# A change to a kernel

A Trainium2 kernel in raw Bass. Each change is traced through the code before it is run; then its result is given, and at the end why.

## The inputs

The reference program's inputs, by name, type and shape:

~~~text
x: float32 [6250, 32]
src: int32 [200000]
dst: int32 [200000]
edge_attr_3: float32 [200000, 3]
edge_attr_32: float32 [200000, 32]
L0_gnn_W: float32 [512, 32]
L0_gnn_b: float32 [32]
L1_gnn_w: float32 [4, 32, 32]
L1_gnn_fc_w: float32 [1, 64]
L1_gnn_fc_b: float32 [1]
L1_gnn_bias: float32 [32]
L2_gnn_W1a: float32 [32, 128]
L2_gnn_b1a: float32 [128]
L2_gnn_W2a: float32 [128, 32]
L2_gnn_b2a: float32 [32]
L2_gnn_W1b: float32 [32, 128]
L2_gnn_b1b: float32 [128]
L2_gnn_W2b: float32 [128, 32]
L2_gnn_b2b: float32 [32]
L3_gnn_lin0_w: float32 [32, 32]
L3_gnn_lin0_b: float32 [32]
L3_gnn_en1_w: float32 [128, 32]
L3_gnn_en1_b: float32 [128]
L3_gnn_en2_w: float32 [1024, 128]
L3_gnn_en2_b: float32 [1024]
L3_gnn_conv_bias: float32 [32]
L3_gnn_gru_wih: float32 [96, 32]
L3_gnn_gru_whh: float32 [96, 32]
L3_gnn_gru_bih: float32 [96]
L3_gnn_gru_bhh: float32 [96]
~~~

## The kernel

This version passes the check below. Parts that the changes do not touch are left out, as marked.

~~~python
import concourse.bass as bass
from concourse import mybir
from contextlib import ExitStack
F32 = mybir.dt.float32
I32 = mybir.dt.int32
ALU = mybir.AluOpType
ACT = mybir.ActivationFunctionType
AXX = mybir.AxisListType.X
P = 128
D = 32
ROW = 40
W_SRC, W_DST, W_SLO, W_DLO, W_A3, W_A32 = 0, 1, 2, 3, 4, 7
NY = 16
HEADS = 4
EH = 128
STEPS = 6
U = 4
Q = 4
class Kit:
    pass
class Steps:
    def __init__(self, engine, sem, base=0):
        self.engine, self.sem, self.base, self.n = engine, sem, base, 0
    def __call__(self, instruction):
        self.n += 1
        instruction.then_inc(self.sem, 1)
        self.engine.wait_ge(self.sem, self.base + self.n)
    def turn(self, i, each):
        return Steps(self.engine, self.sem, self.base + self.n + i * each)
    def skip(self, count):
        self.n += count
def shapes(n_nodes, n_edges):
    k = Kit()
# ... lines 34 to 45 left out
    k.TURNS = k.NT // body
# ... lines 47 to 56 left out
def spread(vector, parts=P):
    return vector.rearrange("(a f) -> a f", a=1).to_broadcast([parts, vector.shape[0]])
def column(vector):
    return vector.rearrange("(p a) -> p a", a=1)
def zero_psum(k, flat, banks, done):
    for b in range(banks):
        last = k.nc.tensor.matmul(flat[:, b * 512:(b + 1) * 512], k.zeros[:, 0:P], k.zeros[:, :],
                                  start=True, stop=True)
    last.then_inc(done, 1)
def layernorm_relu(k, step, x, h, big, small, squares_summed, scaled):
    v = k.nc.vector
    wide = [P, k.NB, D]
# ... lines 69 to 73 left out
    v.tensor_scalar(small[:, 1, :], small[:, 1, :], 1.0 / D, 1e-5, ALU.mult, ALU.add).then_inc(squares_summed, 1)
    step.engine.wait_ge(scaled, 1)
# ... lines 76 to 78 left out
def layernorm_root(k, act, small, squares_summed, scaled):
    act.wait_ge(squares_summed, 1)
    k.nc.scalar.activation(small[:, 1, :], small[:, 1, :], ACT.Sqrt).then_inc(scaled, 1)
def load_and_prepare(k, a):
    nc = k.nc
    with ExitStack() as ctx:
        sb = lambda n, s, d=F32: ctx.enter_context(nc.sbuf_tensor(n, s, d))
        sem = semaphores(k, ctx)
# ... lines 87 to 99 left out
        x_cleared, loaded, consts = sem("x_cleared"), sem("loaded"), sem("consts")
        pad_made, padded, turned, steps = sem("pad_made"), sem("padded"), sem("turned"), sem("prep_steps")
        squares_summed, scaled = sem("squares_summed0"), sem("scaled0")
# ... lines 103 to 105 left out
        def _(sp):
            def load(out, in_):
                sp.dma_start(out, in_).then_inc(loaded, 16)
# ... lines 109 to 161 left out
        def _(pe):
            pe.wait_ge(consts, 5)
            pe.wait_ge(loaded, 16 * n_loads[0])
# ... lines 165 to 170 left out
            flip(tp[0:D, 3, 0:D], lin_rows[:, :], k.ident[0:D, 0:D]).then_inc(turned, 1)
        @block.vector
        def _(dve):
# ... lines 174 to 177 left out
            dve.wait_ge(loaded, 16 * n_loads[0])
# ... lines 179 to 186 left out
            dve.wait_ge(turned, 1)
# ... lines 188 to 196 left out
def place_edges(k, a):
    nc = k.nc
    T1 = k.TC + 1
    with ExitStack() as ctx:
        sb = lambda n, s, d=F32: ctx.enter_context(nc.sbuf_tensor(n, s, d))
        sem = semaphores(k, ctx)
# ... lines 203 to 210 left out
        tiles = sb("tiles", [P, 2, k.NB])
        last = sb("last", [P, 2, k.NB])
# ... lines 213 to 217 left out
        sums = ctx.enter_context(nc.psum_tensor("count_sums", [P, 2, 2, P], F32))
        loaded, cleared, counted, summed = sem("keys_in"), sem("keys_cleared"), sem("counted"), sem("summed")
        steps, numbered, table, tabled = sem("place_steps"), sem("numbered"), sem("table"), sem("tabled")
        block = ctx.enter_context(nc.Block())
        @block.sync
        def _(sp):
            sp.wait_ge(cleared, 1)
            for s, name in enumerate(("src", "dst")):
                sp.dma_start(keys[:, s, 0:k.TC], a[name][0:k.TC * P].rearrange("(p t) -> p t", p=P)).then_inc(loaded, 16)
                sp.dma_start(keys[0:k.REM, s, k.TC:T1], column(a[name][k.TC * P:k.E])).then_inc(loaded, 16)
# ... lines 228 to 246 left out
        def _(dve):
# ... lines 248 to 267 left out
            for s in range(2):
# ... lines 269 to 276 left out
                wide = [P, k.BC, k.NB]
# ... lines 278 to 300 left out
def sort_edges(k, a):
    nc = k.nc
    C = 11
    turns = k.TC // (2 * C)
    assert turns * 2 * C == k.TC
    with ExitStack() as ctx:
        sb = lambda n, s, d=F32: ctx.enter_context(nc.sbuf_tensor(n, s, d))
        sem = semaphores(k, ctx)
        attr3 = sb("attr3", [P, k.TC + 1, 3])
        rows = [sb(f"rows{h}", [P, C, ROW]) for h in range(2)]
        to = [sb(f"to{h}", [P, 2, C], I32) for h in range(2)]
        loaded = sem("attr3_in")
        attr_in = [sem(f"attr32_in{h}") for h in range(2)]
        packed, free, put, cleared = sem("packed"), sem("rows_free"), sem("placed"), sem("rows_cleared")
# ... lines 315 to 373 left out
def read_sorted(k):
    nc = k.nc
    C = k.NT // Q // Q
    with ExitStack() as ctx:
        sb = lambda n, s, d=F32: ctx.enter_context(nc.sbuf_tensor(n, s, d))
        sem = semaphores(k, ctx)
# ... lines 380 to 387 left out
        used, steps, made, stored = sem("sorted_used"), sem("read_steps"), sem("harm_made"), sem("harm_stored")
        n = k.NT // C
        view = [k.edges[s].rearrange("(p t) w -> p t w", p=P) for s in range(2)]
        K = 8
# ... lines 392 to 410 left out
        def _(dve):
# ... lines 412 to 414 left out
            with dve.Fori(0, n // 2) as i:
                for h in range(2):
                    c = 2 * i + h
                    step = Steps(dve, steps, c * K)
                    at = bass.ds(c * C, C)
# ... lines 420 to 466 left out
def project_nodes(k, name, src, rhs, width, sinks, sink, finish=None, store=None):
    nc, G = k.nc, k.G
    with ExitStack() as ctx:
        sb = lambda n, s, d=F32: ctx.enter_context(nc.sbuf_tensor(f"{name}_{n}", s, d))
        pb = lambda n, s: ctx.enter_context(nc.psum_tensor(f"{name}_{n}", s, F32))
        sem = semaphores(k, ctx, f"{name}_")
        group, flat = sb("group", [P, G, D]), sb("flat", [D, G * P])
        turned_ps, product = pb("turned_ps", [D, 1024]), pb("product", [P, 512])
        copied, turned, flattened = sem("copied"), sem("turned"), sem("flattened")
        multiplied, sunk, steps, stored = sem("multiplied"), sem("sunk"), sem("steps"), sem("stored")
# ... lines 477 to 525 left out
def harmonic_table(k):
    nc, G = k.nc, k.G
    with ExitStack() as ctx:
        sb = lambda n, s, d=F32: ctx.enter_context(nc.sbuf_tensor(n, s, d))
        sem = semaphores(k, ctx)
        group, flat, wide = sb("t0_group", [P, G, D]), sb("t0_flat", [D, G * P]), sb("t0_wide", [P, 2, G, NY * D])
        turned_ps = ctx.enter_context(nc.psum_tensor("t0_turned", [D, 1024], F32))
        product = ctx.enter_context(nc.psum_tensor("t0_product", [P, 6, 512], F32))
        copied, turned, flattened = sem("t0_copied"), sem("t0_turned_s"), sem("t0_flattened")
        multiplied, taken, stored = sem("t0_multiplied"), sem("t0_taken"), sem("t0_stored")
# ... lines 536 to 577 left out
def gather(k, pool, s, c, q, free, copied, started, index, table, into, landed, before=0):
# ... lines 579 to 588 left out
        last = k.nc.scalar.activation(hot[:, u, :], k.iota[:, :], ACT.Abs, bias=k.neglo[s][:, bass.ds(c * U + u, 1)])
# ... lines 590 to 592 left out
def blocks_of(k, engine, s, c):
    return [engine.value_load(k.tile_block[0:1, s, bass.ds(c * U + (U + u), 1)], min_val=0, max_val=k.NB - 1)
            for u in range(U)]
def harmonic_layer(k):
    nc, s = k.nc, 1
    with ExitStack() as ctx:
        sb = lambda n, sh, d=F32: ctx.enter_context(nc.sbuf_tensor(n, sh, d))
        pb = lambda n, sh: ctx.enter_context(nc.psum_tensor(n, sh, F32))
        sem = semaphores(k, ctx)
        index = [sb(f"h_index{q}", [P, U], I32) for q in range(Q)]
        got = [sb(f"h_got{q}", [P, U, NY * D]) for q in range(Q)]
        harm = [sb(f"h_harm{q}", [P, U, NY]) for q in range(Q)]
        attr = [sb(f"h_attr{q}", [P, U, D]) for q in range(Q)]
        hot = [sb(f"h_hot{q}", [P, U, P]) for q in range(Q)]
        msg = [sb(f"h_msg{q}", [P, U, D]) for q in range(Q)]
        hidden = [sb(f"h_hidden{q}", [P, U * P]) for q in range(Q)]
        turned = [sb(f"h_turned{q}", [D, U * P]) for q in range(2)]
        product = [sb(f"h_product{h}", [P, U, NY * D]) for h in range(2)]
        big, small = sb("ln_big1", [P, k.NB, D]), sb("ln_small1", [P, 2, k.NB])
        sums = pb("h_sums", [P, 2048])
        turned_ps = [pb(f"h_turned_ps{h}", [D, U * P]) for h in range(2)]
        hidden_ps = [pb(f"h_hidden_ps{h}", [P, U * P]) for h in range(2)]
        free, copied, started = sem("h_free"), sem("h_copied"), sem("h_started")
        landed, base = k.landed, k.landed_base
        loaded = [sem(f"h_loaded{q}") for q in range(Q)]
        stored = [sem(f"h_stored{q}") for q in range(Q)]
        near, made, flipped, flat = sem("h_near"), sem("h_made"), sem("h_flipped"), sem("h_flat")
        hidden_done, hidden_made, multiplied, msg_made = sem("h_hid_done"), sem("h_hid_made"), sem("h_multiplied"), sem("h_msg_made")
        steps, squares_summed, scaled = sem("h_steps"), sem("squares_summed1"), sem("scaled1")
# ... lines 622 to 624 left out
        def _(sp):
            with sp.Fori(0, k.TURNS) as i:
                for q in range(Q):
# ... lines 628 to 630 left out
                    sp.dma_start(attr[q][:, :, :], rows[:, bass.ds(c * U, U), W_A32:W_A32 + D]).then_inc(loaded[q], 16)
# ... lines 632 to 637 left out
        def _(act):
            for q in range(Q):
                act.sem_inc(stored[q], 16)
            with act.Fori(0, k.TURNS) as i:
                for q in range(Q):
# ... lines 643 to 646 left out
                    nc.scalar.activation(turned[q % 2][:, :], turned_ps[q % 2][:, :], ACT.Copy).then_inc(flat, 1)
                    act.wait_ge(near, c + 1)
                    one_hot_of(k, hot[q]).then_inc(made, 1)
# ... lines 650 to 653 left out
                    act.dma_start(k.hid_dram[:, bass.ds(c * (U * P), U * P)], hidden[q][:, :]).then_inc(stored[q], 16)
            for q in range(Q):
                act.wait_ge(stored[q], 16 * (k.TURNS + 1))
            layernorm_root(k, act, small, squares_summed, scaled)
        @block.tensor
        def _(pe):
            pe.sem_inc(free, Q)
            zero_psum(k, sums, 4, steps)
            with pe.Fori(0, k.TURNS) as i:
                for q in range(Q):
                    c = i * Q + q
                    at = blocks_of(k, pe, s, c)
                    pe.wait_ge(loaded[q], 32 * i + 32)
# ... lines 667 to 669 left out
                    pe.wait_ge(flat, c + 1)
                    nc.tensor.matmul(hidden_ps[q % 2][:, :], k.en1[:, :], turned[q % 2][:, :], start=True, stop=True).then_inc(hidden_done, 1)
                    pe.wait_ge(made, c + 1)
                    pe.wait_ge(msg_made, c + 3)
# ... lines 674 to 678 left out
        def _(dve):
            v = nc.vector
            dve.sem_inc(msg_made, 2)
            with dve.Fori(0, k.TURNS) as i:
                for q in range(Q):
                    c = i * Q + q
                    dve.wait_ge(msg_made, c + 1)
                    dve.wait_ge(landed[q], i * (16 * U) + (base + 16 * U))
                    dve.wait_ge(loaded[q], 32 * i + 32)
# ... lines 688 to 691 left out
                    last.then_inc(multiplied, 1)
                    dve.wait_ge(multiplied, c + 1)
                    v.tensor_reduce(msg[q][:, :, :].rearrange("p u o -> p (u o)"),
                                    product[q % 2][:, :, :].rearrange("p u (o j) -> p (u o) j", j=NY), AXX, ALU.add).then_inc(msg_made, 1)
            dve.wait_ge(free, k.TURNS * Q + Q)
# ... lines 697 to 701 left out
def attention_tables(k):
    nc = k.nc
    with ExitStack() as ctx:
        sb = lambda n, s, d=F32: ctx.enter_context(nc.sbuf_tensor(n, s, d))
        sem = semaphores(k, ctx)
# ... lines 707 to 711 left out
        steps, ready, turned, reduced, spread_s, stored = (sem(f"at_{n}") for n in ("steps", "ready", "turned", "reduced", "spread", "stored"))
# ... lines 713 to 715 left out
        def _(dve):
# ... lines 717 to 721 left out
            v.tensor_reduce(least[:, 0:1], moved[:, :, :].rearrange("p b h -> p (b h)"), AXX, ALU.min).then_inc(ready, 1)
            dve.wait_ge(turned, 1)
            v.tensor_reduce(row[:, 0:1], ps[0:1, 0:P], AXX, ALU.min).then_inc(reduced, 1)
# ... lines 725 to 730 left out
        def _(pe):
            pe.wait_ge(ready, 1)
            nc.tensor.transpose(ps[0:1, 0:P], least[:, 0:1], k.ident[:, :]).then_inc(turned, 1)
# ... lines 734 to 741 left out
def attention_maxima(k):
    nc, s = k.nc, 0
    with ExitStack() as ctx:
        sb = lambda n, sh, d=F32: ctx.enter_context(nc.sbuf_tensor(n, sh, d))
        sem = semaphores(k, ctx)
        index = [sb(f"m_index{q}", [P, U], I32) for q in range(Q)]
        got = [sb(f"m_got{q}", [P, U, HEADS]) for q in range(Q)]
        hot = [sb(f"m_hot{q}", [P, U, P]) for q in range(Q)]
# ... lines 750 to 752 left out
        free, copied, started = sem("m_free"), sem("m_copied"), sem("m_started")
        landed, base = k.landed, k.landed_base
        near, made, diag_made, spread_s, taken, kept = (sem(f"m_{n}") for n in ("near", "made", "diag_made", "spread", "taken", "kept"))
# ... lines 756 to 762 left out
        def _(act):
            with act.Fori(0, k.TURNS) as i:
                for q in range(Q):
# ... lines 766 to 768 left out
                    act.wait_ge(near, c + 1)
                    one_hot_of(k, hot[q]).then_inc(made, 1)
        @block.tensor
        def _(pe):
            pe.sem_inc(free, Q)
            with pe.Fori(0, k.TURNS) as i:
                for q in range(Q):
                    c = i * Q + q
                    pe.wait_ge(made, c + 1)
# ... lines 778 to 784 left out
        def _(dve):
            v = nc.vector
            def keep(i, q, half):
                c = i * Q + q
                dve.wait_ge(free, c + 1 + Q)
                v.tensor_reduce(best[half][:, :], spread_ps[half][:, :, :].rearrange("p u (h e) -> p (u h) e", h=HEADS),
                                AXX, ALU.max).then_inc(taken, 1)
                at = blocks_of(k, dve, s, c)
                dve.wait_ge(taken, c + 3)
                for u in range(U):
                    to = k.most[:, bass.ds(at[u], 1), :].rearrange("p a h -> p (a h)")
                    v.tensor_tensor(to, to, best[half][:, u * HEADS:(u + 1) * HEADS], ALU.max).then_inc(kept, 1)
                    dve.wait_ge(kept, c * U + (u + 1))
            def spread_out(i, q, half):
                dve.wait_ge(landed[q], i * (16 * U) + (base + 16 * U))
                wide = [P, U * HEADS, P]
                v.tensor_tensor(diag[half][:, :, :, :].rearrange("p u h e -> p (u h) e"),
                                k.ident[:, :].unsqueeze(1).to_broadcast(wide),
                                got[q][:, :, :].rearrange("p u h -> p (u h)").unsqueeze(2).to_broadcast(wide),
                                ALU.mult).then_inc(diag_made, 1)
            dve.sem_inc(taken, 2)
            with dve.Fori(0, k.TURNS) as i:
# ... lines 807 to 812 left out
    k.landed_base += 1 * k.TURNS * 16 * U
def attention_scores(k):
    nc = k.nc
    with ExitStack() as ctx:
        steps = semaphores(k, ctx)("own_steps")
# ... lines 818 to 820 left out
        def _(dve):
            v = nc.vector
            step = Steps(dve, steps)
            wide = [P, k.NB, HEADS]
            step(v.tensor_scalar(k.own[:, :, 0:HEADS], k.scores[:, :, 0:HEADS], k.fcb[:, 0:1], None, ALU.add))
            step(v.tensor_scalar(own_t[:, :, :], k.most[:, :, :], k.least[:, 0:1], None, ALU.subtract))
            step(v.tensor_tensor(own_t[:, :, :], own_t[:, :, :], k.own[:, :, 0:HEADS], ALU.add))
            step(v.scalar_tensor_tensor(k.own[:, :, HEADS:2 * HEADS], own_t[:, :, :], 0.2, own_t[:, :, :], ALU.mult, ALU.max))
            step(v.memset(k.pooled[:, :, :], 0.0))
def attention_layer(k):
    nc, s, W = k.nc, 0, HEADS * D + HEADS
    with ExitStack() as ctx:
        sb = lambda n, sh, d=F32: ctx.enter_context(nc.sbuf_tensor(n, sh, d))
        pb = lambda n, sh: ctx.enter_context(nc.psum_tensor(n, sh, F32))
        sem = semaphores(k, ctx)
        index = [sb(f"a_index{q}", [P, U], I32) for q in range(Q)]
        got = [sb(f"a_got{q}", [P, U, D + HEADS]) for q in range(Q)]
        hot = [sb(f"a_hot{q}", [P, U, P]) for q in range(Q)]
        cold = [sb(f"a_cold{h}", [P, U, P]) for h in range(2)]
        score = sb("a_score", [P, 2, U, HEADS])
        load = [sb(f"a_load{q}", [P, U, W]) for q in range(Q)]
        turned_ps = [pb(f"a_turned_ps{h}", [P, U * P]) for h in range(2)]
        own_ps = [pb(f"a_own_ps{h}", [P, 512]) for h in range(2)]
# ... lines 844 to 850 stand in the diff
        @block.gpsimd
        def _(pool):
            with pool.Fori(0, k.TURNS) as i:
                for q in range(Q):
# ... lines 855 to 860 stand in the diff
                    act.wait_ge(free, c + 1)
                    one_hot_away(k, s, c, hot[q], near)
                    act.wait_ge(near, c + 1)
# ... lines 864 to 873 stand in the diff
                for q in range(Q):
                    c = i * Q + q
                    pe.wait_ge(made, c + 1)
                    for u in range(U):
                        last = nc.tensor.transpose(turned_ps[q % 2][:, u * P:(u + 1) * P], hot[q][:, u, :], k.ident[:, :])
                    last.then_inc(turned, 1)
                    at = blocks_of(k, pe, s, c)
                    pe.wait_ge(flat, c + 1)
                    for u in range(U):
# ... lines 883 to 922 stand in the diff
    with ExitStack() as ctx:
        sb = lambda n, s, d=F32: ctx.enter_context(nc.sbuf_tensor(n, s, d))
        sem = semaphores(k, ctx)
        share = sb("o_share", [P, k.NB, HEADS])
        group, flat = sb("o_group", [P, G, P]), sb("o_flat", [P, G * P])
        big, small = sb("ln_big2", [P, k.NB, D]), sb("ln_small2", [P, 2, k.NB])
        turned_ps = ctx.enter_context(nc.psum_tensor("o_turned", [P, 1024], F32))
        product = ctx.enter_context(nc.psum_tensor("o_product", [P, 512], F32))
        ready, turned, flattened, multiplied, steps = (sem(f"o_{n}") for n in ("ready", "turned_s", "flattened", "multiplied", "steps"))
        squares_summed, scaled = sem("squares_summed2"), sem("scaled2")
        K = G + 2
        block = ctx.enter_context(nc.Block())
        @block.vector
        def _(dve):
            v = nc.vector
            step = Steps(dve, steps)
            step(v.tensor_scalar(share[:, :, :], k.pooled[:, :, HEADS * D:HEADS * D + HEADS], 1e-30, float(HEADS), ALU.max, ALU.mult))
            step(v.reciprocal(share[:, :, :], share[:, :, :]))
            with dve.Fori(0, k.NG) as g:
                turn = step.turn(g, K)
                for j in range(G):
                    wide = [P, HEADS, D]
                    turn(v.tensor_tensor(group[:, j, :].rearrange("p (h f) -> p h f", h=HEADS),
                                         k.pooled[:, bass.ds(g * G + j, 1), 0:HEADS * D].rearrange("p a (h f) -> p (a h) f", h=HEADS),
                                         share[:, bass.ds(g * G + j, 1), :].rearrange("p a h -> p (a h)").unsqueeze(2).to_broadcast(wide), ALU.mult))
                dve.sem_inc(ready, 1)
                dve.wait_ge(multiplied, g + 1)
                x = k.X[:, bass.ds(g * G, G), :]
                turn(v.tensor_tensor(x, x, product[:, 0:G * D].rearrange("p (j f) -> p j f", f=D), ALU.add))
                turn(v.tensor_tensor(x, x, k.b1[:, :].unsqueeze(1).to_broadcast([P, G, D]), ALU.add))
                assert turn.n == K
            step.skip(K * k.NG)
            layernorm_relu(k, step, k.X, k.H, big, small, squares_summed, scaled)
        @block.tensor
        def _(pe):
            with pe.Fori(0, k.NG) as g:
# ... lines 959 to 961 left out
                last.then_inc(turned, 1)
                pe.wait_ge(flattened, g + 1)
                for j in range(G):
                    last = nc.tensor.matmul(product[:, j * D:(j + 1) * D], flat[:, j * P:(j + 1) * P], k.w1[:, :], start=True, stop=True)
                last.then_inc(multiplied, 1)
        @block.scalar
        def _(act):
            with act.Fori(0, k.NG) as g:
                act.wait_ge(turned, g + 1)
                nc.scalar.activation(flat[:, :], turned_ps[:, 0:G * P], ACT.Copy).then_inc(flattened, 1)
            layernorm_root(k, act, small, squares_summed, scaled)
def node_networks(k):
    nc, G = k.nc, k.G
    half = G * P // 2
    with ExitStack() as ctx:
        sb = lambda n, s, d=F32: ctx.enter_context(nc.sbuf_tensor(n, s, d))
        sem = semaphores(k, ctx)
        group, flat = sb("n_group", [P, G, D]), sb("n_flat", [D, G * P])
        inner = sb("n_inner", [P, 2, G * P])
        second = sb("n_second", [P, k.NB, D])
        turned_ps = ctx.enter_context(nc.psum_tensor("n_turned", [D, 1024], F32))
        inner_ps = ctx.enter_context(nc.psum_tensor("n_inner_ps", [P, 2, 2, 512], F32))
        outer_ps = ctx.enter_context(nc.psum_tensor("n_outer_ps", [P, 2, 256], F32))
        copied, turned, flattened, first_done, first_made, second_done, steps, stored = (
            sem(f"n_{n}") for n in ("copied", "turned_s", "flattened", "first_done", "first_made", "second_done", "steps", "stored"))
        block = ctx.enter_context(nc.Block())
        @block.gpsimd
        def _(pool):
            with pool.Fori(0, k.NG) as g:
                pool.wait_ge(turned, g + 1)
                nc.gpsimd.tensor_copy(group[:, :, :], k.H[:, bass.ds(g * G, G), :]).then_inc(copied, 1)
        @block.tensor
        def _(pe):
            pe.sem_inc(turned, 1)
            pe.sem_inc(steps, 2)
            with pe.Fori(0, k.NG) as g:
# ... lines 998 to 1000 left out
                last.then_inc(turned, 1)
# ... lines 1002 to 1008 left out
                pe.wait_ge(steps, 2 * g + 2)
# ... lines 1010 to 1015 left out
        def _(act):
            with act.Fori(0, k.NG) as g:
                act.wait_ge(turned, g + 2)
                nc.scalar.activation(flat[:, :], turned_ps[:, 0:G * P], ACT.Copy).then_inc(flattened, 1)
# ... lines 1020 to 1025 left out
        def _(dve):
            with dve.Fori(0, k.NG) as g:
                dve.wait_ge(second_done, g + 1)
                for n, to in enumerate((k.first, second)):
                    nc.vector.tensor_tensor(to[:, bass.ds(g * G, G), :], outer_ps[:, n, 0:G * D].rearrange("p (j f) -> p j f", f=D),
                                            k.b2out[:, n, :].unsqueeze(1).to_broadcast([P, G, D]), ALU.add).then_inc(steps, 1)
        @block.sync
        def _(sp):
            sp.wait_ge(steps, 2 * k.NG + 2)
            sp.dma_start(rows_of(k.second_table), second[:, :, :]).then_inc(stored, 16)
            sp.wait_ge(stored, 16)
def gating_layer(k):
    nc, W = k.nc, 2 * D
    with ExitStack() as ctx:
        sb = lambda n, sh, d=F32: ctx.enter_context(nc.sbuf_tensor(n, sh, d))
        sem = semaphores(k, ctx)
        index = [sb(f"g_index{q}", [P, U], I32) for q in range(Q)]
        got = [sb(f"g_got{q}", [P, U, D]) for q in range(Q)]
        attr = [sb(f"g_attr{q}", [P, U, D]) for q in range(Q)]
        hot = [sb(f"g_hot{q}", [P, U, P]) for q in range(Q)]
        load = [sb(f"g_load{q}", [P, U, W]) for q in range(Q)]
# ... lines 1047 to 1049 left out
        sums = ctx.enter_context(nc.psum_tensor("g_sums", [P, banks * 512], F32))
        free, copied, started = sem("g_free"), sem("g_copied"), sem("g_started")
        landed, base = k.landed, k.landed_base
        loaded = [sem(f"g_loaded{q}") for q in range(Q)]
        near, made, squashed, gated_s, steps = (sem(f"g_{n}") for n in ("near", "made", "squashed", "gated_s", "steps"))
        norms = [(sem(f"squares_summed{n}"), sem(f"scaled{n}")) for n in (3, 4)]
        chunks = k.TURNS * Q
        block = ctx.enter_context(nc.Block())
        @block.sync
        def _(sp):
            for s in range(2):
                rows = k.edges[s].rearrange("(p t) w -> p t w", p=P)
                with sp.Fori(0, k.TURNS) as i:
                    for q in range(Q):
                        c = i * Q + q
                        sp.wait_ge(free, c + (s * chunks + 1))
                        sp.dma_start(attr[q][:, :, :], rows[:, bass.ds(c * U, U), W_A32:W_A32 + D]).then_inc(loaded[q], 16)
# ... lines 1067 to 1073 left out
        def _(act):
            for s in range(2):
                with act.Fori(0, k.TURNS) as i:
                    for q in range(Q):
                        c = i * Q + q
                        act.wait_ge(free, c + (s * chunks + 1))
                        one_hot_away(k, s, c, hot[q], near)
                        act.wait_ge(loaded[q], i * 16 + (s * k.TURNS + 1) * 16)
                        nc.scalar.activation(load[q][:, :, 0:D], attr[q][:, :, :], ACT.Sigmoid).then_inc(squashed, 1)
                        act.wait_ge(near, c + (s * chunks + 1))
                        one_hot_of(k, hot[q]).then_inc(made, 1)
            for squares_summed, scaled in norms:
                layernorm_root(k, act, small, squares_summed, scaled)
        @block.tensor
        def _(pe):
            pe.sem_inc(free, Q)
            zero_psum(k, sums, banks, steps)
            for s in range(2):
                with pe.Fori(0, k.TURNS) as i:
                    for q in range(Q):
                        c = i * Q + q
                        at = blocks_of(k, pe, s, c)
                        pe.wait_ge(made, c + (s * chunks + 1))
                        pe.wait_ge(gated_s, c + (s * chunks + 1))
                        for u in range(U):
                            last = nc.tensor.matmul(sums[:, bass.ds(at[u] * W, W)], hot[q][:, u, :], load[q][:, u, :],
                                                    start=False, stop=True, skip_group_check=True)
                        last.then_inc(free, 1)
        @block.vector
        def _(dve):
            v = nc.vector
            for s in range(2):
                with dve.Fori(0, k.TURNS) as i:
                    for q in range(Q):
                        c = i * Q + q
                        dve.wait_ge(landed[q], i * (16 * U) + (base + (s * k.TURNS + 1) * 16 * U))
                        dve.wait_ge(squashed, c + (s * chunks + 1))
                        v.tensor_tensor(load[q][:, :, D:W], load[q][:, :, 0:D], got[q][:, :, :], ALU.mult).then_inc(gated_s, 1)
            dve.wait_ge(free, 2 * chunks + Q)
            step = Steps(dve, steps, 1)
            total = sums[:, 0:k.NB * W].rearrange("p (b t f) -> p b t f", t=2, f=D)
            step(v.tensor_scalar(quotient[:, :, :], total[:, :, 0, :], 1e-7, None, ALU.add))
            step(v.reciprocal(quotient[:, :, :], quotient[:, :, :]))
            step(v.tensor_tensor(quotient[:, :, :], quotient[:, :, :], total[:, :, 1, :], ALU.mult))
# ... lines 1118 to 1120 left out
            step(v.tensor_tensor(k.X[:, :, :], k.X[:, :, :], gated[:, :, :], ALU.add))
            layernorm_relu(k, step, k.X, k.H, big, small, *norms[1])
    k.landed_base += 2 * k.TURNS * 16 * U
def edge_conditioned_layer(k, out):
    nc, s, G = k.nc, 1, k.G
    chunks, tiles = k.TURNS * Q, k.TURNS * Q * U
    W = 2 * D
    with ExitStack() as ctx:
        sb = lambda n, sh, d=F32: ctx.enter_context(nc.sbuf_tensor(n, sh, d))
        sem = semaphores(k, ctx)
        index = [sb(f"e_index{q}", [P, U], I32) for q in range(Q)]
        got = [sb(f"e_got{q}", [P, U, W]) for q in range(Q)]
# ... lines 1133 to 1139 stand in the diff
        gates, fresh = sb("e_gates", [P, G, 4 * D]), sb("e_fresh", [P, G, D])
        edge_w = [ctx.enter_context(nc.psum_tensor(f"e_w{h}", [P, D * D], F32)) for h in range(2)]
        sums = ctx.enter_context(nc.psum_tensor("e_sums", [P, 2048], F32))
# ... lines 1143 to 1149 stand in the diff
        passed = sem("e_passed")
        cleared, cleared_ps = sem("e_cleared"), sem("e_cleared_ps")
        RK = 7
        block = ctx.enter_context(nc.Block())
        n_out = out.shape[0]
        @block.sync
        def _(sp):
            with sp.Fori(0, STEPS) as r:
                sp.wait_ge(t_taken, (r + 1) * (k.NG + 1))
                sp.dma_start(rows_of(k.round_table), table[:, :, :]).then_inc(t_stored, 16)
                with sp.Fori(0, k.TURNS) as i:
                    for q in range(Q):
                        c = i * Q + q
                        sp.wait_ge(free, r * (chunks + 1) + c + 2)
                        sp.dma_start(hidden[q][:, :, :].rearrange("p u e -> p (u e)"),
                                     k.hid_dram[:, bass.ds(c * (U * P), U * P)]).then_inc(loaded[q], 16)
            sp.wait_ge(cleared, 2)
# ... lines 1167 to 1170 left out
        def _(pool):
            g_ = nc.gpsimd
            with pool.Fori(0, STEPS) as r:
                pool.wait_ge(free, r * (chunks + 1) + Q)
                pool.sem_inc(passed, 1)
                g_.memset(hot[Q - 1][:, :, :], 0.0).then_inc(blank, 1)
                with pool.Fori(0, k.NG) as g:
# ... lines 1178 to 1180 left out
                    g_.tensor_copy(group[:, :, :], k.H[:, bass.ds(g * G, G), :]).then_inc(t_copied, 1)
                pool.wait_ge(t_stored, r * 16 + 16)
                pool.sem_inc(passed, 1)
                with pool.Fori(0, k.TURNS) as i:
                    for q in range(Q):
                        c = i * Q + q
                        pool.wait_ge(free, r * (chunks + 1) + c + 2)
                        g_.tensor_copy(index[q][:, :], k.other[s][:, bass.ds(c * U, U)]).then_inc(copied, 1)
                        pool.wait_ge(copied, r * chunks + c + 1)
                        pool.sem_inc(started, 1)
                        for u in range(U):
                            g_.indirect_dma_start(got[q][:, u, :], None, k.round_table,
                                                  bass.IndirectOffsetOnAxis(ap=index[q][:, u:u + 1], axis=0)).then_inc(landed[q], 16)
        @block.scalar
# ... lines 1195 to 1200 stand in the diff
                    act.wait_ge(t_turned, n + 2)
                    a_.activation(flat[:, :], edge_w[0][0:D, 0:G * P], ACT.Copy).then_inc(t_flat, 1)
                with act.Fori(0, k.TURNS) as i:
                    for q in range(Q):
                        c = i * Q + q
                        act.wait_ge(free, r * (chunks + 1) + c + 2)
# ... lines 1207 to 1212 stand in the diff
                    a_.activation(both_flat[:, :], edge_w[0][0:W, 0:G * P], ACT.Copy).then_inc(r_flat, 1)
                    act.wait_ge(r_gated, n + 1)
                    a_.activation(gates[:, :, 0:2 * D], gates[:, :, 0:2 * D], ACT.Sigmoid).then_inc(r_squashed, 1)
                    act.wait_ge(r_fresh, n + 1)
                    a_.activation(fresh[:, :, :], fresh[:, :, :], ACT.Tanh).then_inc(r_tanh, 1)
        @block.tensor
# ... lines 1219 to 1227 stand in the diff
                with pe.Fori(0, k.NG) as g:
                    n = r * k.NG + g
                    pe.wait_ge(t_copied, n + 1)
                    for j in range(G):
                        last = t_.transpose(edge_w[0][0:D, j * P:(j + 1) * P], group[:, j, :], k.ident[:, :])
                    last.then_inc(t_turned, 1)
                    pe.wait_ge(t_flat, n + 1)
                    pe.wait_ge(t_taken, r * (k.NG + 1) + g + 1)
                    for j in range(G):
                        last = t_.matmul(edge_w[1][:, j * D:(j + 1) * D], flat[:, j * P:(j + 1) * P], k.en2_b[:, :], start=True, stop=True)
                    last.then_inc(t_done, 1)
                zero_psum(k, sums, 4, cleared_ps)
                pe.wait_ge(blank, r + 1)
                pe.wait_ge(t_taken, (r + 1) * (k.NG + 1))
                pe.sem_inc(passed, 1)
                with pe.Fori(0, k.TURNS) as i:
                    for q in range(Q):
                        c = i * Q + q
                        before = (q - 1) % Q
                        at = [pe.value_load(k.tile_block[0:1, s, bass.ds(c * U + u, 1)], min_val=0, max_val=k.NB - 1) for u in range(U)]
                        pe.wait_ge(loaded[q], (r * k.TURNS + i) * 16 + 16)
                        for u in range(U):
                            t = r * tiles + c * U + u
                            pe.wait_ge(multiplied, t + 1)
                            for m in range(2):
                                last = t_.matmul(edge_w[u % 2][:, m * 512:(m + 1) * 512], hidden[q][:, u, :],
                                                 k.w2[:, m * 512:(m + 1) * 512], start=True, stop=True)
# ... lines 1255 to 1267 stand in the diff
                    n = r * k.NG + g
                    pe.wait_ge(r_ready, n + 1)
                    pe.sem_inc(passed, 1)
                    for j in range(G):
                        last = t_.transpose(edge_w[0][0:W, j * P:(j + 1) * P], both[:, j, :], k.ident[:, :])
                    last.then_inc(r_turned, 1)
                    pe.wait_ge(r_flat, n + 1)
                    for j in range(G):
                        last = t_.matmul(edge_w[1][:, j * P:(j + 1) * P], both_flat[:, j * P:(j + 1) * P], k.rgru[:, :], start=True, stop=True)
                    last.then_inc(r_done, 1)
# ... lines 1278 to 1287 stand in the diff
                dve.sem_inc(t_taken, 1)
                with dve.Fori(0, k.NG) as g:
                    n = r * k.NG + g
                    at = bass.ds(g * G, G)
                    dve.wait_ge(t_done, n + 1)
                    v.tensor_copy(table[:, at, D:W], edge_w[1][:, 0:G * D].rearrange("p (j f) -> p j f", f=D))
                    v.tensor_copy(table[:, at, 0:D], k.H[:, at, :]).then_inc(t_taken, 1)
                with dve.Fori(0, k.TURNS) as i:
# ... lines 1296 to 1312 stand in the diff
                    n = r * k.NG + g
                    step = Steps(dve, r_steps, n * RK + 1)
                    at = bass.ds(g * G, G)
                    wide = [P, G, D]
                    z = both[:, :, 0:D]
                    total = sums[:, bass.ds(g * (G * D), G * D)].rearrange("p (j f) -> p j f", f=D)
                    step(v.tensor_tensor(z, total, k.conv_b[:, :].unsqueeze(1).to_broadcast(wide), ALU.add))
                    step(v.tensor_scalar(z, z, 0.0, None, ALU.max))
                    v.tensor_copy(both[:, :, D:W], k.H[:, at, :]).then_inc(r_ready, 1)
                    dve.wait_ge(r_done, n + 1)
                    v.tensor_tensor(gates[:, :, :], edge_w[1][:, 0:G * P].rearrange("p (j f) -> p j f", f=P),
                                    k.gate_b[:, :].unsqueeze(1).to_broadcast([P, G, P]), ALU.add).then_inc(r_gated, 1)
                    dve.wait_ge(r_squashed, n + 1)
                    reset, update = gates[:, :, 0:D], gates[:, :, D:2 * D]
                    step(v.tensor_tensor(fresh[:, :, :], reset, gates[:, :, 3 * D:4 * D], ALU.mult))
# ... lines 1328 to 1330 left out
                    step(v.tensor_tensor(z, both[:, :, D:W], fresh[:, :, :], ALU.subtract))
                    step(v.tensor_tensor(z, z, update, ALU.mult))
                    step(v.tensor_tensor(k.H[:, at, :], z, fresh[:, :, :], ALU.add))
                    assert step.n == RK
            v.tensor_tensor(k.X[:, :, :], k.X[:, :, :], k.H[:, :, :], ALU.add).then_inc(cleared, 1)
def build(nc, a, out):
# ... lines 1337 to 1348 left out
    with ExitStack() as ctx:
        sb = lambda n, s, d=F32: ctx.enter_context(nc.sbuf_tensor(n, s, d))
# ... lines 1351 to 1362 left out
        k.landed = [ctx.enter_context(nc.semaphore(f"landed{q}")) for q in range(Q)]
# ... lines 1364 to 1377 left out
        with ExitStack() as inner:
            k.scores, k.most, k.own, k.pooled = (
                inner.enter_context(nc.sbuf_tensor(n, [P, k.NB, w], F32))
# ... lines 1381 to 1409 left out
~~~

## The check

Each version is built for the chip and then run in the instruction-level simulator with its race detector on. The run must end, and the outputs must be finite and agree with the reference within bounds. A version can fail by a data race, a semaphore race, a deadlock, NaN or inf, wrong values, a read of memory that it has not written, or a refusal by the build. The simulator fills memory that was never written with NaN and refuses most reads of bytes that still belong to an earlier tile.

## Change 1, to the kernel above

~~~diff
--- before.py
+++ after.py
@@ -844,7 +844,8 @@
         sums = [pb(f"a_sums{h}", [P, U, 256]) for h in range(2)]
         free, copied, started = sem("a_free"), sem("a_copied"), sem("a_started")
         landed, base = k.landed, k.landed_base
-        near, made, turned, flat, owned, steps = (sem(f"a_{n}") for n in ("near", "made", "turned", "flat", "owned", "steps"))
+        near, made, turned, flat, owned, steps, summed = (
+            sem(f"a_{n}") for n in ("near", "made", "turned", "flat", "owned", "steps", "summed"))
         scored, powered, loaded, added = (sem(f"a_{n}") for n in ("scored", "powered", "loaded", "added"))
         K = 4
         block = ctx.enter_context(nc.Block())
@@ -855,6 +856,9 @@
                     gather(k, pool, s, i * Q + q, q, free, copied, started, index, k.near_table, got, landed)
         @block.scalar
         def _(act):
+            def power(i, q):
+                act.wait_ge(scored, i * Q + (q + 1))
+                nc.scalar.activation(load[q][:, :, HEADS * D:W], score[:, q % 2, :, :], ACT.Exp).then_inc(powered, 1)
             with act.Fori(0, k.TURNS) as i:
                 for q in range(Q):
                     c = i * Q + q
@@ -864,10 +868,17 @@
                     one_hot_of(k, hot[q]).then_inc(made, 1)
                     act.wait_ge(turned, c + 1)
                     nc.scalar.activation(cold[q % 2][:, :, :].rearrange("p u e -> p (u e)"), turned_ps[q % 2][:, :], ACT.Copy).then_inc(flat, 1)
-                    act.wait_ge(scored, c + 1)
-                    nc.scalar.activation(load[q][:, :, HEADS * D:W], score[:, q % 2, :, :], ACT.Exp).then_inc(powered, 1)
+                    if q >= 1:
+                        power(i, q - 1)
+                power(i, Q - 1)
         @block.tensor
         def _(pe):
+            def sum_up(i, q):
+                pe.wait_ge(loaded, i * Q + (q + 1))
+                pe.wait_ge(added, i * Q + (q + 1))
+                for u in range(U):
+                    last = nc.tensor.matmul(sums[q % 2][:, u, 0:W], hot[q][:, u, :], load[q][:, u, :], start=True, stop=True)
+                last.then_inc(free, 1)
             pe.sem_inc(free, Q)
             pe.sem_inc(added, 2)
             with pe.Fori(0, k.TURNS) as i:
@@ -883,40 +894,51 @@
                         last = nc.tensor.matmul(own_ps[q % 2][:, u * 2 * HEADS:(u + 1) * 2 * HEADS], cold[q % 2][:, u, :],
                                                 k.own[:, bass.ds(at[u], 1), :].rearrange("p a h -> p (a h)"), start=True, stop=True)
                     last.then_inc(owned, 1)
-                    pe.wait_ge(loaded, c + 1)
-                    pe.wait_ge(added, c + 1)
-                    for u in range(U):
-                        last = nc.tensor.matmul(sums[q % 2][:, u, 0:W], hot[q][:, u, :], load[q][:, u, :], start=True, stop=True)
-                    last.then_inc(free, 1)
+                    if q >= 1:
+                        sum_up(i, q - 1)
+                sum_up(i, Q - 1)
         @block.vector
         def _(dve):
             v = nc.vector
+            def rate(i, q):
+                c = i * Q + q
+                step = Steps(dve, steps, c * K)
+                dve.wait_ge(landed[q], i * (16 * U) + (base + 16 * U))
+                dve.wait_ge(owned, c + 1)
+                own = own_ps[q % 2][:, 0:U * 2 * HEADS].rearrange("p (u t h) -> p u t h", t=2, h=HEADS)
+                z = score[:, q % 2, :, :]
+                step(v.tensor_tensor(z, got[q][:, :, D:D + HEADS], own[:, :, 0, :], ALU.add))
+                step(v.scalar_tensor_tensor(z, z, 0.2, z, ALU.mult, ALU.max))
+                step(v.tensor_tensor(z, z, own[:, :, 1, :], ALU.subtract))
+                step(v.tensor_scalar(z, z, 0.0, None, ALU.min))
+                dve.sem_inc(scored, 1)
+            def weigh(i, q):
+                dve.wait_ge(powered, i * Q + (q + 1))
+                for u in range(U):
+                    wide = [P, HEADS, D]
+                    last = v.tensor_tensor(load[q][:, u, 0:HEADS * D].rearrange("p (h f) -> p h f", h=HEADS),
+                                           got[q][:, u, 0:D].unsqueeze(1).to_broadcast(wide),
+                                           load[q][:, u, HEADS * D:W].unsqueeze(2).to_broadcast(wide), ALU.mult)
+                last.then_inc(loaded, 1)
+            def add(i, q):
+                c = i * Q + q
+                step = Steps(dve, summed, c * U)
+                at = blocks_of(k, dve, s, c)
+                dve.wait_ge(free, c + 1 + Q)
+                for u in range(U):
+                    to = k.pooled[:, bass.ds(at[u], 1), :].rearrange("p a w -> p (a w)")
+                    step(v.tensor_tensor(to, to, sums[q % 2][:, u, 0:W], ALU.add))
+                dve.sem_inc(added, 1)
             with dve.Fori(0, k.TURNS) as i:
                 for q in range(Q):
-                    c = i * Q + q
-                    step = Steps(dve, steps, c * (K + U))
-                    dve.wait_ge(landed[q], i * (16 * U) + (base + 16 * U))
-                    dve.wait_ge(owned, c + 1)
-                    own = own_ps[q % 2][:, 0:U * 2 * HEADS].rearrange("p (u t h) -> p u t h", t=2, h=HEADS)
-                    z = score[:, q % 2, :, :]
-                    step(v.tensor_tensor(z, got[q][:, :, D:D + HEADS], own[:, :, 0, :], ALU.add))
-                    step(v.scalar_tensor_tensor(z, z, 0.2, z, ALU.mult, ALU.max))
-                    step(v.tensor_tensor(z, z, own[:, :, 1, :], ALU.subtract))
-                    step(v.tensor_scalar(z, z, 0.0, None, ALU.min))
-                    dve.sem_inc(scored, 1)
-                    dve.wait_ge(powered, c + 1)
-                    for u in range(U):
-                        wide = [P, HEADS, D]
-                        last = v.tensor_tensor(load[q][:, u, 0:HEADS * D].rearrange("p (h f) -> p h f", h=HEADS),
-                                               got[q][:, u, 0:D].unsqueeze(1).to_broadcast(wide),
-                                               load[q][:, u, HEADS * D:W].unsqueeze(2).to_broadcast(wide), ALU.mult)
-                    last.then_inc(loaded, 1)
-                    at = blocks_of(k, dve, s, c)
-                    dve.wait_ge(free, c + 1 + Q)
-                    for u in range(U):
-                        to = k.pooled[:, bass.ds(at[u], 1), :].rearrange("p a w -> p (a w)")
-                        step(v.tensor_tensor(to, to, sums[q % 2][:, u, 0:W], ALU.add))
-                    dve.sem_inc(added, 1)
+                    rate(i, q)
+                    if q >= 1:
+                        weigh(i, q - 1)
+                    if q >= 2:
+                        add(i, q - 2)
+                weigh(i, Q - 1)
+                add(i, Q - 2)
+                add(i, Q - 1)
     k.landed_base += 1 * k.TURNS * 16 * U
 def attention_output(k):
     nc, G = k.nc, k.G
@@ -1133,7 +1155,7 @@
         hidden = [sb(f"e_hidden{q}", [P, U, P]) for q in range(Q)]
         hot = [sb(f"e_hot{q}", [P, U, P]) for q in range(Q)]
         msg = [sb(f"e_msg{q}", [P, U, D]) for q in range(Q)]
-        product = [sb(f"e_product{h}", [P, 2, D * D]) for h in range(2)]
+        product = [sb(f"e_product{h}", [P, U, D, D + 1]) for h in range(2)]
         table = sb("e_table", [P, k.NB, W])
         group, flat = sb("e_group", [P, G, D]), sb("e_flat", [D, G * P])
         both, both_flat = sb("e_both", [P, G, W]), sb("e_both_flat", [W, G * P])
@@ -1143,7 +1165,8 @@
         free, copied, started = sem("e_free"), sem("e_copied"), sem("e_started")
         landed, base = k.landed_last, 0
         loaded = [sem(f"e_loaded{q}") for q in range(Q)]
-        near, made, w_made, multiplied, msg_made, blank = (sem(f"e_{n}") for n in ("near", "made", "w_made", "multiplied", "msg_made", "blank"))
+        near, made, joined, w_made, multiplied, msg_made, blank = (
+            sem(f"e_{n}") for n in ("near", "made", "joined", "w_made", "multiplied", "msg_made", "blank"))
         t_copied, t_turned, t_flat, t_done, t_taken, t_stored = (sem(f"et_{n}") for n in ("copied", "turned", "flat", "done", "taken", "stored"))
         r_ready, r_turned, r_flat, r_done, r_gated, r_squashed, r_fresh, r_tanh, r_steps = (
             sem(f"er_{n}") for n in ("ready", "turned", "flat", "done", "gated", "squashed", "fresh", "tanh", "steps"))
@@ -1195,6 +1218,7 @@
         def _(act):
             a_ = nc.scalar
             act.sem_inc(made, 1)
+            act.sem_inc(joined, 1)
             with act.Fori(0, STEPS) as r:
                 with act.Fori(0, k.NG) as g:
                     n = r * k.NG + g
@@ -1207,6 +1231,9 @@
                         one_hot_away(k, s, c, hot[q], near)
                         act.wait_ge(near, r * chunks + c + 1)
                         one_hot_of(k, hot[q]).then_inc(made, 1)
+                        act.wait_ge(landed[q], (r * k.TURNS + i) * (16 * U) + (base + 16 * U))
+                        act.wait_ge(msg_made, r * (tiles + 1) + c * U + 1)
+                        a_.activation(product[q % 2][:, :, :, D], got[q][:, :, D:W], ACT.Copy).then_inc(joined, 1)
                 with act.Fori(0, k.NG) as g:
                     n = r * k.NG + g
                     act.wait_ge(r_turned, n + 1)
@@ -1219,9 +1246,8 @@
         def _(pe):
             t_ = nc.tensor
             def add_up(q, u, block_no):
-                to = sums[:, bass.ds(block_no * D, D)]
-                t_.matmul(to, hot[q][:, u, :], msg[q][:, u, :], start=False, stop=True, skip_group_check=True)
-                return t_.matmul(to, hot[q][:, u, :], got[q][:, u, D:W], start=False, stop=True, skip_group_check=True)
+                return t_.matmul(sums[:, bass.ds(block_no * D, D)], hot[q][:, u, :], msg[q][:, u, :],
+                                 start=False, stop=True, skip_group_check=True)
             pe.sem_inc(free, Q)
             pe.sem_inc(t_turned, 1)
             with pe.Fori(0, STEPS) as r:
@@ -1255,13 +1281,13 @@
                             last.then_inc(w_made, 1)
                             if u == 0:
                                 pe.wait_ge(made, r * chunks + c + 1)
-                                pe.wait_ge(msg_made, r * (2 * chunks) + c * 2 + 2)
+                            pe.wait_ge(msg_made, r * (tiles + 1) + c * U + (u + 2))
                             last = add_up(before, u, at[u])
                         last.then_inc(free, 1)
                 at = [pe.value_load(k.tile_block[0:1, s, bass.ds(chunks * U + u, 1)], min_val=0, max_val=k.NB - 1) for u in range(U)]
                 pe.wait_ge(made, (r + 1) * chunks + 1)
-                pe.wait_ge(msg_made, (r + 1) * (2 * chunks) + 2)
                 for u in range(U):
+                    pe.wait_ge(msg_made, (r + 1) * (tiles + 1) + (u + 1))
                     last = add_up(Q - 1, u, at[u])
                 last.then_inc(free, 1)
                 with pe.Fori(0, k.NG) as g:
@@ -1278,10 +1304,11 @@
         @block.vector
         def _(dve):
             v = nc.vector
-            for q in range(Q - 1, Q):
-                v.memset(got[q][:, :, :], 0.0).then_inc(cleared, 1)
-                v.memset(msg[q][:, :, :], 0.0).then_inc(msg_made, 1)
-            dve.sem_inc(msg_made, 1)
+            def sum_up(q, u):
+                v.tensor_reduce(msg[q][:, u, :], product[q % 2][:, u, :, :], AXX, ALU.add).then_inc(msg_made, 1)
+            v.memset(product[1][:, U - 1, :, :], 0.0).then_inc(cleared, 1)
+            dve.wait_ge(cleared, 1)
+            v.memset(msg[Q - 1][:, :, :], 0.0).then_inc(msg_made, U)
             dve.sem_inc(multiplied, 2)
             dve.sem_inc(r_steps, 1)
             with dve.Fori(0, STEPS) as r:
@@ -1296,17 +1323,23 @@
                     for q in range(Q):
                         c = i * Q + q
                         dve.wait_ge(landed[q], (r * k.TURNS + i) * (16 * U) + (base + 16 * U))
-                        for pair in range(U // 2):
-                            dve.wait_ge(msg_made, r * (2 * chunks) + c * 2 + (pair + 1))
-                            for u in (2 * pair, 2 * pair + 1):
-                                t = r * tiles + c * U + u
-                                dve.wait_ge(w_made, t + 1)
-                                v.tensor_tensor(product[pair][:, u % 2, :].rearrange("p (o i) -> p o i", i=D),
-                                                edge_w[u % 2][:, :].rearrange("p (o i) -> p o i", i=D),
-                                                got[q][:, u, 0:D].unsqueeze(1).to_broadcast([P, D, D]), ALU.mult).then_inc(multiplied, 1)
-                            dve.wait_ge(multiplied, r * tiles + c * U + (2 * pair + 4))
-                            v.tensor_reduce(msg[q][:, 2 * pair:2 * pair + 2, :].rearrange("p u o -> p (u o)"),
-                                            product[pair][:, :, :].rearrange("p u (o i) -> p (u o) i", i=D), AXX, ALU.add).then_inc(msg_made, 1)
+                        dve.wait_ge(msg_made, r * (tiles + 1) + c * U + 1)
+                        for u in range(U):
+                            t = r * tiles + c * U + u
+                            dve.wait_ge(w_made, t + 1)
+                            v.tensor_tensor(product[q % 2][:, u, :, 0:D],
+                                            edge_w[u % 2][:, :].rearrange("p (o i) -> p o i", i=D),
+                                            got[q][:, u, 0:D].unsqueeze(1).to_broadcast([P, D, D]), ALU.mult).then_inc(multiplied, 1)
+                            dve.wait_ge(multiplied, t + 2)
+                            if u == 0:
+                                dve.wait_ge(joined, r * chunks + c + 1)
+                                sum_up((q - 1) % Q, U - 1)
+                            else:
+                                if u == 1:
+                                    dve.wait_ge(joined, r * chunks + c + 2)
+                                sum_up(q, u - 1)
+                dve.wait_ge(multiplied, (r + 1) * tiles + 2)
+                sum_up(Q - 1, U - 1)
                 dve.wait_ge(free, (r + 1) * (chunks + 1) + Q)
                 dve.sem_inc(passed, 1)
                 with dve.Fori(0, k.NG) as g:
~~~

### Trace

1. Hunks in order.
- Attention: new semaphore `summed`.
- ACT: the Exp becomes `power`, one chunk late (`score`, `load`, `scored`, `powered`).
- PE: the `sums` matmuls become `sum_up`, one chunk late (`loaded`, `added`, `free`).
- DVE: split into `rate`, `weigh`, `add` (`steps` base `c*K`, `summed` base `c*U`).
- Edge layer: `product` becomes [P,U,D,D+1], indexed by `q % 2`; new semaphore `joined`, seeded with 1.
- ACT: copies `got[q][:, :, D:W]` into column D of `product`.
- PE: second matmul of `add_up` dropped; `msg_made` waits per tile.
- DVE: new preamble, one reduce per tile, one tile late, one extra reduce per round.

2. Attention, liveness in turn 0. ACT: made0, flat0, made1, flat1, power0, ..., flat3, power2, power3. PE: turned0, owned0, turned1, owned1, sum0, turned2, owned2, sum1, turned3, owned3, sum2, sum3. DVE: rate0, rate1, weigh0, rate2, weigh1, add0, rate3, weigh2, add1, weigh3, add2, add3. sum0 needs weigh0, which needs rate1 (owned1, earlier on PE) and power0. sum2 needs `added>=3`: seed 2 plus add0, which precedes weigh2. sum3 needs `added>=4`, add1, which needs `free>=6` from sum1. Turn 1 ACT needs `free>=5` from sum0. No cycle.

3. Attention buffers. rate(c+2) rewrites `score[:, q%2]`; weigh(c) precedes it on DVE and waited `powered>=c+1`. PE rewrites `own_ps` for c+2 after sum(c), which waited `loaded>=c+1`; weigh(c) follows the stepped rate(c). ACT rewrites `cold` for c+2 after power(c), which waited `scored`, itself behind `owned>=c+1`. `turned_ps` for c+2 follows `pe.wait_ge(flat, c+2)`. `sums[q%2]` is guarded by `added>=c+1`, add(c-2). power(c+4) writes `load[q]` after `act.wait_ge(free, c+5)`, sum(c). `steps` takes 4 per `rate`, `summed` 4 per `add`, both in chunk order; bases match.

4. Edge counts. `msg_made` starts at 4. Each round adds `tiles + 1`: the first reduce of chunk 0 is a dummy on (Q-1, U-1), then one per tile. The dummy of round r brings the count to r(tiles+1)+5; tile (c,u) brings it to r(tiles+1)+6+4c+u. In the loop PE waits for r(tiles+1)+4c+u+2 = 6+4(c-1)+u: exactly tile (c-1,u). For c=0: 2,3,4 met by the seed, u=3 needs 5, the dummy. At the round end it waits r(tiles+1)+tiles+2+u = 6+4(chunks-1)+u; matches.

5. Does the late reduce deadlock against PE? Tile (c-1,3) is reduced after the product of (c,0); PE needs it only at u=3, after `w_made` for (c,0). PE at tile t needs `multiplied>=t+1`, product t-2, available. `dve.wait_ge(multiplied, t + 2)` is product t-1, the one being reduced (seed 2). `joined>=r*chunks+c+2` is ACT's copy for chunk c, which needs `free>=c+2` (seed 4, so add_up of chunk c-3, issued in PE trip c-2... earlier), `landed[q]` and reduces of chunk c-2. All lie earlier; no cycle.

6. Reuse of `product[q % 2]` by chunk c after chunk c-2. The last reader is the reduce of (c-2,3), count r(tiles+1)+6+4(c-2)+3 = r(tiles+1)+4c+1. Both `act.wait_ge(msg_made, r*(tiles+1)+c*U+1)` and the DVE wait name that value. For c=1 it is 5, the dummy, which reads `product[1][:, 3]`; covered. For c=0, r>=1 the value r(tiles+1)+1 is tile (chunks-1,0) of the previous round, later than chunk chunks-2; closed.

7. First reads. The dummy in round 0 reads `product[1][:, U-1, :, :]`, set by the memset and closed by `dve.wait_ge(cleared, 1)`. PE trip c=0 reads `msg[3]` (memset) and `hot[3]` (`blank`); it no longer reads `got[3]`, so the dropped memset is not missed. `cleared` still ends at 2 for `sp.wait_ge(cleared, 2)`. Apart from that dummy, column D is written by ACT before each reduce via `joined`. Math: the reduce over 33 adds the bias term that the dropped matmul scattered; equal.

8. The dummy write to `msg[3][:, 3, :]` in round 0. The previous writer is `v.memset(msg[Q - 1][:, :, :], 0.0).then_inc(msg_made, U)`. It raises the count by 4 on completion, 0 to 4; `dve.wait_ge(msg_made, 1)` at c=0 can be met only by it. The write is ordered. The waits for 1, 2 and 3 sit inside one increment of 4, but only one increment can meet them. Whether the builder or simulator objects to a compute increment of 4: the Trainium skill ("Trainium Kernel Development and Optimization") says compute semaphores increment by 1, which marks this line as a risk.

9. Dummy in rounds r>=1. It writes `msg[3][:, 3]`, last read by the round-end `add_up`; DVE waited `free>=(r+1)*(chunks+1)+Q` after that. The last writer, the final `sum_up`, is ordered through PE's wait and `free`. It reads `product[1][:,3]`, finite old data times a zeroed `hot[3]`.

10. Overwriting `msg[q]` for chunk c against PE's read of chunk c-4 in trip c-3. Reduce (c,0) follows `w_made` of (c,1), a matmul issued after trip c-3; matmuls complete in program order per "TensorE: Matmul & The Clock Gate". Also `landed[q]` lies behind `pool.wait_ge(free, c+2)`, whose level is step 11. For c=3 the trip-0 reads of `msg[3]` give `free=5`, which the gather of chunk 3 waits for; closed.

11. Gather into `got[q]` for chunk c waits `free >= r*(chunks+1)+c+2`. With seed 4, PE trip j raises `free` to 5+j, so the wait is trip c-3, the add_up of chunk c-4 (step 5's "c-2" is corrected to c-3). The new reader of `got[q]` is ACT's copy for chunk c-4. Chain: copy, `joined`, DVE wait at u==1, reduces, `msg_made`, PE wait, add_up, `free`. The reduce of (c-4,0) comes after the `joined` wait, so the copy is finished before the gather. DVE's products on `got` precede reduces through `multiplied`; product (c-4,3) is waited at t+2 of the next tile or the final wait.

12. ACT copy and DVE products write interleaved, disjoint elements of `product[q%2]`, with no order between the copy and the products of u = 0 and 1: column D against columns 0:D. No byte is shared; a detector that works on address ranges would see overlap, and the Trainium skill does not say how it compares patterns. The strided [P,4,32] output with step 33 steps along the partition only; legal. SBUF growth: 2×16896 against 2×8192 bytes, 17 KiB more; the total cannot be formed.

13. `msg_made` has one producer engine; `joined` one. Are ACT's and PE's waits on `msg_made` ambiguous? Reduces increment in DVE queue order, one per instruction.

14. Weighing. No certain fault appears: counts in steps 4 to 6 match exactly. The riskiest new access is ACT's copy into `product[q % 2][:, :, :, D]`, closed against old readers by `act.wait_ge(msg_made, r * (tiles + 1) + c * U + 1)` and against new ones by `joined`; its bytes are disjoint from DVE's. Residual risks are step 12 and the increment by U in step 8. The forecast is a pass.

Verdict before the run: it passes the check (chance of passing: 66 in 100).

### Result

The version passed the check.

## Why change 1 passed

A near version failed with a data race:

~~~text
PsumBankConflict: PSUM bank conflict (core 0): DVE READ(e_w0) and the earlier Activation READ(e_w0) both use PSUM bank 0, partitions 0-31, and nothing orders them: the earlier instruction is Activation instruction #13060 and engine DVE is only synchronized with Activation instructions through #13053.
Prior Instruction I-6937 : ACT Activation wait:S[e_w_made]>=R[Activation_tmp_6934] out=[dt.float32@e_product0_set+26:[[4224, 128], [33, 32]]] in=[dt.float32@e_w0_set+26:[[1024, 128], [32, 32]], 0, dt.float32@e_got0_set+26:[[256, 128], [1, 1]], 0] func=ActivationFunctionType.Copy 
[cut]
~~~

From that version to this one (the hunks that bear on the fault; 4 others are left out):

~~~diff
--- before.py
+++ after.py
@@ -17,5 +17,4 @@
 U = 4
 Q = 4
-AI = 6
 class Kit:
     pass
@@ -1237,10 +1235,4 @@
                         act.wait_ge(msg_made, r * (tiles + 1) + c * U + 1)
                         a_.activation(product[q % 2][:, :, :, D], got[q][:, :, D:W], ACT.Copy).then_inc(joined, 1)
-                        for u in range(U):
-                            act.wait_ge(w_made, r * tiles + c * U + (u + 1))
-                            w = edge_w[u % 2][:, :].rearrange("p (o i) -> p o i", i=D)
-                            for m in range(D - AI, D):
-                                last = a_.activation(product[q % 2][:, u, :, m], w[:, :, m], ACT.Copy, scale=got[q][:, u, m:m + 1])
-                            last.then_inc(scaled, 1)
                 with act.Fori(0, k.NG) as g:
                     n = r * k.NG + g
@@ -1337,9 +1328,8 @@
                             t = r * tiles + c * U + u
                             dve.wait_ge(w_made, t + 1)
-                            v.tensor_tensor(product[q % 2][:, u, :, 0:D - AI],
-                                            edge_w[u % 2][:, :].rearrange("p (o i) -> p o i", i=D)[:, :, 0:D - AI],
-                                            got[q][:, u, 0:D - AI].unsqueeze(1).to_broadcast([P, D, D - AI]), ALU.mult).then_inc(multiplied, 1)
+                            v.tensor_tensor(product[q % 2][:, u, :, 0:D],
+                                            edge_w[u % 2][:, :].rearrange("p (o i) -> p o i", i=D),
+                                            got[q][:, u, 0:D].unsqueeze(1).to_broadcast([P, D, D]), ALU.mult).then_inc(multiplied, 1)
                             dve.wait_ge(multiplied, t + 2)
-                            dve.wait_ge(scaled, t + 2)
                             if u == 0:
                                 dve.wait_ge(joined, r * chunks + c + 1)
~~~

The tightest spot is that ACT and DVE now both work on `product[q % 2]` for one chunk. It holds because ACT's new copy reads only SBUF (`got[q][:, :, D:W]`) and writes only column D. Within the tile loop DVE alone reads PSUM, through the full-width `edge_w[u % 2][:, :].rearrange("p (o i) -> p o i", i=D)`. ACT's other reads of `edge_w[0]` precede `t_flat` and `r_flat`, which PE waits on before its later writes.

The near version gave the last `AI = 6` columns to ACT, which read `w[:, :, m]` from `edge_w`. The message's `e_w0_set+26`, step 32, is m = D − AI = 26. Both engines were released by the same `w_made` count. `dve.wait_ge(scaled, t + 2)` stood after the DVE product and, if `scaled` is seeded with 2 as `multiplied` is (that line is not printed), named tile t−1, so nothing ordered the two reads of tile t. The unnamed DVE read is likely that product.

The rule comes from the Trainium skill, "PSUM — Partial Sum Buffer": two engines on one bank and quadrant collide, even read against read at disjoint columns. The message agrees. The present version's behaviour on a chip is not run.

The trace in hindsight. Steps 4 to 6 decided it; their `msg_made` counts recount correctly. Step 5 is false in "add_up of chunk c-3, issued in PE trip c-2": `free >= c+2` with seed 4 is trip c−3, adding chunk c−4, as step 11 corrects. No step checked PSUM bank sharing between ACT and DVE, where the near version broke. Reuse of the attention `got[q]` by `gather`, whose lines are left out, went unmentioned. The pass settles, for the build and the simulator only, step 12's interleaved writes, the SBUF growth and step 8's increment by `U`; the skill still says compute increments are 1, and the chip is not run.

To carry over. When a change gives ScalarE a share of work beside VectorE, list the PSUM banks each reads in the same window. Two unordered reads of one bank and quadrant by two engines conflict even at disjoint columns.
